# A change to a kernel

A Trainium2 kernel in raw Bass. Each change is traced through the code before it is run; then its result is given, and at the end why.

## The inputs

The reference program's inputs, by name, type and shape:

~~~text
L0_attn_x: float32 [2, 1024, 512]
L0_attn_w_qkv: float32 [768, 512]
L0_attn_b_qkv: float32 [768]
L0_attn_w_o: float32 [512, 512]
L0_attn_b_o: float32 [512]
L0_ffn_W: float32 [512, 512]
L0_ffn_lora_A: float32 [32, 512]
L0_ffn_lora_B: float32 [512, 32]
L0_ffn_magnitude: float32 [512]
L1_attn_w_qkv: float32 [768, 512]
L1_attn_b_qkv: float32 [768]
L1_attn_w_o: float32 [512, 256]
L1_attn_b_o: float32 [512]
L1_ffn_W_base: float32 [512, 512]
L1_ffn_b_base: float32 [512]
L1_ffn_W_router: float32 [8, 512]
L1_ffn_lora_A: float32 [8, 16, 512]
L1_ffn_lora_B: float32 [8, 512, 16]
~~~

## The kernel

This version passes the check below. Parts that the changes do not touch are left out, as marked.

~~~python
import itertools
from contextlib import ExitStack
import numpy as np
import concourse.bass as bass
from concourse import mybir
F32 = mybir.dt.float32
F32R = mybir.dt.float32r
BF16 = mybir.dt.bfloat16
U32 = mybir.dt.uint32
ALU = mybir.AluOpType
ACT = mybir.ActivationFunctionType
AX = mybir.AxisListType
P = 128
BATCH, SEQ, D = 2, 1024, 512
NT = SEQ // P
KC = D // P
HALF = 512
EPS = 1e-5
EXPERTS, RANK = 8, 16
ER = EXPERTS * RANK
NEG = -1e30
SHIFT_DELAY = 3
class Attention:
    def __init__(self, name, q_heads, kv_heads, dim, scale, row_tiles, rope, ahead, slack):
        self.name, self.dim, self.scale, self.rope = name, dim, scale, rope
        self.row_tiles = row_tiles
        self.tile_rows = P // row_tiles
        self.unit_heads = 2 * row_tiles
        self.ahead = ahead
        self.slack = slack
        self.units = q_heads // self.unit_heads
        self.kv_heads = kv_heads
        self.grouped = q_heads != kv_heads
        self.q_feats, self.kv_feats = q_heads * dim, kv_heads * dim
# ... lines 35 to 44 left out
        self.lag = 2 if row_tiles == 2 else 3
        self.chunks = 2 * self.units
        self.steps = [(c, j, max(HALF * c, P * j), HALF * (c + 1) - max(HALF * c, P * j))
                      for c in range(2) for j in range(4 * c + 4)]
        self.last_step = [3, len(self.steps) - 1]
# ... lines 50 to 52 left out
    def kv_head(self, u, r, i):
        return 2 * (u // 2) + r if self.grouped else 2 * u + i
    def score_rows(self, r, n):
        return slice(self.tile_rows * r, self.tile_rows * r + n)
# ... lines 57 to 67 left out
        self.diagonal = [j >= 4 * c for c, j, _, _ in self.steps]
        self.masks_before = [sum(len(ev) for ev, d in zip(self.events[:k], self.diagonal) if d)
                             for k in range(len(self.steps) + 1)]
    def step_of(self, e):
        u, n = divmod(e, self.unit_events)
        return u * len(self.steps) + max(k for k in range(len(self.steps)) if self.events_before[k] <= n)
    def probs_at(self, u, k, r, i):
        e = u * self.unit_events + self.events_before[k]
        w = self.steps[k][3]
        if self.row_tiles == 1:
            return e, i, 0
        if 2 * w <= HALF:
            return e, r, i * w
        return e + i, r, 0
# ... lines 82 to 92 left out
        self.max_ops_to = list(itertools.accumulate(len(m[3]) for m in self.max_banks))
        self.unit_max_ops = self.max_ops_to[-1]
# ... lines 95 to 99 left out
    def feature_order(self):
        q = []
        for u in range(self.units):
            for i in range(2):
                for r in range(self.row_tiles):
                    q.append(self.q_head(u, r, i))
        q = (np.array(q)[:, None] * self.dim + np.arange(self.dim)).reshape(-1)
        return np.concatenate([q, np.arange(self.q_feats, self.feats)])
    def q_head(self, u, r, i):
        group = 2 * (u // 2) + r
        return 4 * group + 2 * (u % 2) + i if self.grouped else 2 * u + i
    def output_order(self):
        heads = [self.q_head(u, r, i) for u in range(self.units) for r, i in self.heads]
        return (np.array(heads)[:, None] * self.dim + np.arange(self.dim)).reshape(-1)
    def plan_ring(self):
        ns = len(self.steps)
# ... lines 116 to 120 left out
        def wanted(units_done):
            behind = max(0, 1 - units_done / catch_up) * (per * self.ahead - start)
            return int(per * (self.ahead + units_done) - behind)
        self.ring_at = [[[] for _ in range(self.slots)] for _ in range(total + self.lag + 4)]
        self.ring_first = []
        width = [s[3] for s in self.steps]
        done, due_m = 0, []
        def push(dst, upto):
            nonlocal done
            while done < min(upto, len(banks)):
                u, n = banks[done]
                dst.append(("max", u, n))
                for x in due_m:
                    x[1] -= 1
                while due_m and due_m[0][1] <= 0:
                    dst.append(("shift", *due_m.pop(0)[0]))
                if n + 1 in self.max_banks_of:
                    due_m.append([(u, self.max_banks_of.index(n + 1)), SHIFT_DELAY])
                done += 1
# ... lines 140 to 155 left out
        self.ring = self.ring_first + [x for step in self.ring_at for slot in step for x in slot]
        self.ring_len = len(self.ring)
        self.norm_at = [i for i, item in enumerate(self.ring) if item[0] == "norm"]
# ... lines 159 to 161 left out
LN_RANK = {FFN_A: 0, QKV0: 1, FFN_B: 2, MOE_A: 3, QKV1: 4, MOE_B: 5}
UPD_RANK = {FFN_A: 0, WO0: 1, FFN_B: 2, MOE_A: 3, WO1: 4, MOE_B: 5}
BIAS_RANK = {WO0: 0, MOE_A: 1, WO1: 2, MOE_B: 3}
MOE_RANK = {MOE_A: 0, MOE_B: 1}
CHAINS = [[FFN_A, QKV0], [WO0, FFN_B, MOE_A, QKV1], [WO1, MOE_B]]
ATT = {QKV0: A0, QKV1: A1}
WO_ATT = {WO0: A0, WO1: A1}
HOME = {FFN_A: "E", QKV0: "O", WO0: "O", FFN_B: "E", MOE_A: "X", QKV1: "O", WO1: "E", MOE_B: "O"}
class Signal:
    def __init__(self, nc, ctx, name, per_seq):
        self.sem = ctx.enter_context(nc.semaphore(name))
        self.per_seq = per_seq
    def at(self, b, n):
        return b * self.per_seq + n
def build(nc, x_in, rope_cos, rope_sin, W, scratch, out):
    ctx = ExitStack()
    with ctx:
        def sb(name, shape, dt=F32):
            return ctx.enter_context(nc.sbuf_tensor(name, shape, dt))
        def signal(name, per_seq):
            return Signal(nc, ctx, name, per_seq)
        def wait(eng, sig, b, n):
            if b > 0 or n > 0:
                eng.wait_ge(sig.sem, sig.at(b, n))
        x = sb("x", [P, NT, D])
        features = sb("features", [P, KC * SEQ])
# ... lines 188 to 202 left out
        expert_no = sb("expert_no", [P, EXPERTS])
        minus_half = sb("minus_half", [P, 1])
        stats = sb("stats", [P, 2, 6])
        mv = sb("mv", [P, 3, 2])
        var_eps = sb("var_eps", [P, 3, 1])
        rstd = sb("rstd", [P, 3, 1])
        top = sb("top", [P, 8])
        top_at = sb("top_at", [P, 8], U32)
        top_atf = sb("top_atf", [P, 2])
        route = sb("route", [P, 8])
        gate = sb("gate", [P, 2, EXPERTS])
        maxes = sb("maxes", [P, 2, 2, 4, NT])
        shifts = sb("shifts", [P, 2, 32], F32R)
        shiftT = sb("shiftT", [32, 2, P])
        heads_raw = sb("heads_raw", [P, 2, HALF])
        hw_mem = sb("hw_mem", [P, 4, P])
        hw = [hw_mem[:, i, :] for i in range(2)]
        hwT = [hw_mem[:, 2 + i, :] for i in range(2)]
        inv_sum = sb("inv_sum", [P, 16])
        work = probs.rearrange("p n c q -> p (n c q)")
        at = [0]
        def carve(n):
            at[0] += n
            return work[:, at[0] - n:at[0]]
        xn = [carve(D) for _ in range(2)]
        qkv = [carve(768) for _ in range(3)]
        rot = [carve(640) for _ in range(2)]
        rc = carve(640)
        rs = carve(640)
        assert at[0] <= 6144
        eff_mem = features[:, 0:KC * D]
        eff = eff_mem.rearrange("p (k n) -> p k n", k=KC)
        whl_raw = features[:, 2048:2048 + KC * (ER + EXPERTS)].rearrange("p (k n) -> p k n", k=KC)
        ones = features[:, 2600:2728]
        dora_a = features[0:32, 2728:3240]
        dora_b = features[0:32, 3240:3752]
        magnitude = heads_raw[:, 0, :]
        dora_sq = work[:, 1024:3072].rearrange("p (k n) -> p k n", k=KC)
# ... lines 241 to 245 left out
        def weights(st, part):
            n = ATT[st].feats if st in ATT else D
            kc = 2 if st == WO1 else KC
            return regions[HOME[st]][part][:, 0:kc * n].rearrange("p (k n) -> p k n", k=kc)
        def q_stack(a, t):
            return features[:, 2048 * (t % 2):2048 * (t % 2) + 4 * a.q_feats].rearrange("p (h w) -> p h w", w=4 * a.dim)
        def k_stack(a, t):
            mem = (heads_raw[:, t % 2, :] if a is A0 else features[:, 2048 * (t % 2) + 1024:2048 * (t % 2) + 2048])
            return mem.rearrange("p (h w) -> p h w", w=4 * a.dim)
        def queries(a, u):
            n = a.first_block + 2 * u
            return ops[:, n:n + 2, :].rearrange("p n s -> p (n s)").rearrange("p (c i s) -> p c i s", c=2, i=2)
        def keys(a, u, i):
            return ops[:, a.first_block + a.q_blocks + (u // 2 if a.grouped else 2 * u + i), :]
        def values(a):
            w = a.dim + 1
            return v_mem[:, 0:NT * 8 * w].rearrange("p (t h w) -> p t h w", t=NT, h=8)
        bank = ctx.enter_context(nc.psum_tensor("bank", [P, 8, 512], F32))
# ... lines 264 to 266 left out
        def piece_bank(m, t):
            return bank[:, (6 if t < 4 else 0) + m % 2, :]
        scores = bank[:, 0:4, :]
        ring = [bank[:, 4, :], bank[:, 5, :], bank[:, 7, :]]
# ... lines 271 to 274 left out
        staged = {n: ctx.enter_context(nc.semaphore(f"staged_{n}")) for n in ("wqkv0", "wo0", "base", "wqkv1", "wo1")}
        s_early = ctx.enter_context(nc.semaphore("tables_loaded"))
        s_w = ctx.enter_context(nc.semaphore("biases_loaded"))
        s_scratch = ctx.enter_context(nc.semaphore("dora_weight_stored"))
        s_ffn_in = ctx.enter_context(nc.semaphore("ffn_inputs_loaded"))
        s_eff = {n: ctx.enter_context(nc.semaphore(f"eff_{n}")) for n in
# ... lines 281 to 286 left out
        def chunks_before(st):
            return sum(chunks_of[:st])
# ... lines 289 to 306 left out
        hwT_ready = signal("hwT_ready", 2 * NT)
        qs = {}
        for st, a in ATT.items():
            n = a.name
# ... lines 311 to 317 left out
            s["constants"] = signal(f"{n}_stack_constants", 6)
            s["v_ones"] = signal(f"{n}_v_ones", 1)
            s["v"] = signal(f"{n}_v_ready", NT)
            s["piece"] = signal(f"{n}_pieces_turned", a.pieces * NT)
            s["evA"] = signal(f"{n}_pieces_ready", a.pieces * NT)
            s["shift_rows"] = [signal(f"{n}_shift_rows{i}", 16 * a.shift_loads * a.units) for i in range(2)]
            s["ring_full"] = signal(f"{n}_ring_full", a.ring_len)
            s["max_done"] = signal(f"{n}_max_done", a.units * a.unit_max_ops)
            s["shift_step"] = signal(f"{n}_shift_step", 3 * a.units)
            s["shift"] = signal(f"{n}_shift_ready", a.chunks)
            s["shiftT"] = signal(f"{n}_shiftT_ready", a.chunks)
            ne = a.units * a.unit_events
            s["scored"] = signal(f"{n}_scores_ready", ne)
            s["exp"] = signal(f"{n}_exp_done", ne)
            s["masked"] = signal(f"{n}_masked", a.units * a.masks_before[-1])
            s["pv"] = signal(f"{n}_values_done", a.units * len(a.steps))
            s["raw"] = signal(f"{n}_heads_raw", a.chunks)
            s["inv"] = signal(f"{n}_inverse_sum", a.chunks)
            s["normed"] = signal(f"{n}_heads_ready", a.chunks)
            qs[st] = s
        def normed(st, b, eng):
            eng.wait_ge(qs[st]["normed"].sem, qs[st]["normed"].at(b, ATT[st].chunks))
        block = ctx.enter_context(nc.Block())
        items = [[(st, t) for st in chain for t in range(NT)] for chain in CHAINS]
        @block.sync
        def _(sp):
            sp.dma_start(dora_a, W["ffn_a"]).then_inc(s_ffn_in, 16)
            sp.dma_start(dora_b, W["ffn_b"]).then_inc(s_ffn_in, 16)
            sp.dma_start(eff, W["ffn_w"].rearrange("(k p) n -> p k n", p=P)).then_inc(s_ffn_in, 16)
            sp.dma_start(magnitude, W["mag"].partition_broadcast(P)).then_inc(s_ffn_in, 16)
            def load_x(b):
                for t in range(NT):
                    wait(sp, x_stored[t], b, 0)
                    sp.dma_start(x[:, t, :], x_in[b, t * P:(t + 1) * P, :]).then_inc(x_loaded[t].sem, 16)
            def store_x(b):
                for t in range(NT):
                    sp.wait_ge(x_new.sem, x_new.at(b, UPD_RANK[MOE_B] * NT + t + 1))
                    sp.dma_start(out[b, t * P:(t + 1) * P, :], x[:, t, :]).then_inc(x_stored[t].sem, 16)
            def load_tables():
                sp.dma_start(cos2[:, :, :], rope_cos.rearrange("(t p) c -> p t c", p=P)).then_inc(s_early, 16)
                sp.dma_start(sin2[:, :, :], rope_sin.rearrange("(t p) c -> p t c", p=P)).then_inc(s_early, 16)
                sp.dma_start(whl_raw, W["hl"].rearrange("(k p) n -> p k n", p=P)).then_inc(s_early, 16)
            def load_biases():
                for dst, src in ((bx[WO0], W["bo0"]), (bx[WO1], W["bo1"]), (bx[MOE_A], W["bbase"])):
                    sp.dma_start(dst[:, :], src.partition_broadcast(P)).then_inc(s_w, 16)
                sp.dma_start(wlora[:, :], W["lora_b"]).then_inc(s_w, 16)
            def load_weights(b, st):
                name = {QKV0: "wqkv0", QKV1: "wqkv1", WO0: "wo0", WO1: "wo1", MOE_A: "base", MOE_B: "base"}.get(st, "dora")
                if name in staged:
                    sp.wait_ge(staged[name], 16)
                sp.dma_start(weights(st, 1).bitcast(F32), scratch[name].rearrange("(k p) n -> p k n", p=P)
                             ).then_inc(w_loaded[st].sem, 16)
                if st in ATT:
                    sp.dma_start(bqkv[:, :], W["bqkv0" if st == QKV0 else "bqkv1"].partition_broadcast(P)
                                 ).then_inc(bqkv_loaded.sem, 16)
            def after(b, st):
                wait(sp, prod_ready, b, (st + 1) * NT)
            def load_shifts(b, st, u, c):
                a, s = ATT[st], qs[st]
                sp.wait_ge(s["shiftT"].sem, s["shiftT"].at(b, 2 * u + c + 1))
                n = 4 * a.unit_heads
                for part in range(2):
                    for r in range(a.row_tiles):
                        row, at = a.tile_rows * r + a.part_rows + part, part * n + 8 * r
                        sp.dma_start(queries(a, u)[row:row + 1, c, :, :].bitcast(F32).rearrange("o i (t s) -> o (i t) s", s=P),
                                     shiftT[at:at + 8, c, :]).then_inc(s["shift_rows"][c].sem, 16)
            def attention(b, st):
                a, s = ATT[st], qs[st]
                for u in range(a.units):
                    load_shifts(b, st, u, 0)
                    load_shifts(b, st, u, 1)
                    if st == QKV0 and u in (3, 5):
                        sp.wait_ge(s["pv"].sem, s["pv"].at(b, (u - 1) * len(a.steps)))
                        load_weights(b, FFN_B if u == 3 else MOE_A)
            def stage(name):
                sp.dma_start(scratch[name], W[name]).then_inc(staged[name], 16)
# ... lines 394 to 424 left out
        def _(pe):
# ... lines 426 to 431 left out
            for k in range(KC):
                pe.wait_ge(s_eff["sq"], k + 1)
                last = mm(bank[:, 4, :], ones, dora_sq[:, k, :], start=(k == 0), stop=(k == KC - 1))
            last.then_inc(s_eff["norm"], 1)
            def turn_x(b, st, t):
                n = st * NT + t
# ... lines 438 to 442 left out
                else:
                    pe.wait_ge(xn_ready.sem, xn_ready.at(b, LN_RANK[st] * NT + t + 1))
                    src, kc = xn[n % 2], KC
                wait(pe, xT_ready, b, n - 1)
                for k in range(kc):
                    last = nc.tensor.transpose(turn[n % 2][:, k * P:(k + 1) * P], src[:, k * P:(k + 1) * P], identf[:])
                last.then_inc(turned.sem, 1)
            def begin(b, st, t):
                n = st * NT + t
                pe.wait_ge(xT_ready.sem, xT_ready.at(b, n + 1))
                if n >= 2:
                    st2, t2 = divmod(n - 2, NT)
                    read, m = (qs[st2]["qkv"], t2 + 1) if st2 in ATT else (x_new, UPD_RANK[st2] * NT + t2 + 1)
                    wait(pe, read, b, m)
                else:
                    wait(pe, x_new, b, n - 1)
                return n
            def three_passes(dst, n, hi, lo, lora=False, between=None):
                x_hi, x_lo = xT[:, n % 2, 0, :, :], xT[:, n % 2, 1, :, :]
                kc = hi.shape[1]
                for k in range(kc):
                    mm(dst, x_hi[:, k, :], hi[:, k, :], start=(k == 0), stop=False)
                    mm(dst, x_hi[:, k, :], lo[:, k, :], start=False, stop=False)
                    last = mm(dst, x_lo[:, k, :], hi[:, k, :], start=False, stop=(k == kc - 1 and not lora))
                    if between is not None:
                        between()
                return last
# ... lines 470 to 482 left out
            def router(b, st, t):
                n = begin(b, st, t)
                three_passes(prod[n % 2][:, 1, 0:ER + EXPERTS], n, whl[:, 0, :, :], whl[:, 1, :, :]
                             ).then_inc(hl_ready.sem, 1)
            def turn_hw(b, st, t):
                n, r = st * NT + t, MOE_RANK[st] * NT + t
                pe.wait_ge(hw_ready.sem, hw_ready.at(b, r + 1))
                nc.tensor.transpose(prod[n % 2][:, 1, 256:256 + P], hw[r % 2], identf[:]).then_inc(hw_turned.sem, 1)
            def lora(b, st, t):
                n, r = st * NT + t, MOE_RANK[st] * NT + t
                pe.wait_ge(hwT_ready.sem, hwT_ready.at(b, r + 1))
                mm(prod[n % 2][:, 0, :], hwT[r % 2], wlora[:, :], start=False, stop=True).then_inc(prod_ready.sem, 1)
            def turn_piece(b, st, t, n):
# ... lines 496 to 504 left out
                for k in range(4):
                    blk = 4 * n + k
                    rows, h = (q_stack(a, t), blk) if blk < a.q_blocks else (k_stack(a, t), blk - a.q_blocks)
                    src = rows[:, a.row_tiles * h:a.row_tiles * (h + 1), :].rearrange("p h w -> p (h w)")
                    last = nc.tensor.transpose(dst[:, k * P:(k + 1) * P], src, identf[:])
                last.then_inc(s["piece"].sem, 1)
            def ring_item(b, st, i):
                a, s = ATT[st], qs[st]
                kind, u, n = a.ring[i]
                dst = ring[i % 3]
                if i >= 3:
                    ring_free(b, st, i)
                elif i == 0:
                    pe.wait_ge(s["qkv"].sem, s["qkv"].at(b, NT))
                    pe.wait_ge(s["evA"].sem, s["evA"].at(b, 4 * a.pieces))
                if kind == "max":
                    t, kp, w, heads_in, diag = a.max_banks[n]
                    if u == 0:
                        pe.wait_ge(s["evA"].sem, s["evA"].at(b, a.pieces * (t + 1)))
                    for h, (r, hi) in enumerate(heads_in):
                        rows = a.score_rows(r, a.part_rows)
                        last = mm(dst[:, h * w:(h + 1) * w], queries(a, u)[rows, t // 4, hi, t % 4 * P:(t % 4 + 1) * P],
                                  keys(a, u, hi)[rows, HALF * kp:HALF * kp + w], start=True, stop=True)
                elif kind == "shift":
                    m = 8 * a.unit_heads
                    pe.wait_ge(s["shift"].sem, s["shift"].at(b, 2 * u + n + 1))
                    last = nc.tensor.transpose(dst[0:m, 0:P], shifts[:, n, 0:m].bitcast(F32), identf[:])
                else:
                    c = 2 * u + n
                    pe.wait_ge(s["raw"].sem, s["raw"].at(b, c + 1))
                    for j in range(4):
                        last = nc.tensor.transpose(dst[:, j * P:(j + 1) * P],
                                                   heads_raw[:, c % 2, j * P:(j + 1) * P], identf[:])
                last.then_inc(s["ring_full"].sem, 1)
            def ring_free(b, st, i):
                a, s = ATT[st], qs[st]
                kind, u, n = a.ring[i - 3]
                read, m = {"max": (s["max_done"], u * a.unit_max_ops + a.max_ops_to[n]), "shift": (s["shiftT"], 2 * u + n + 1),
                           "norm": (s["normed"], 2 * u + n + 1)}[kind]
                pe.wait_ge(read.sem, read.at(b, m))
            def chain(b, its):
                for i in range(len(its) + 6):
                    if i < len(its):
                        turn_x(b, *its[i])
                    if 2 <= i < len(its) + 2 and its[i - 2][0] in MOE_RANK:
                        turn_hw(b, *its[i - 2])
                    if 1 <= i < len(its) + 1 and its[i - 1][0] in MOE_RANK:
                        router(b, *its[i - 1])
                    if 2 <= i < len(its) + 2 and its[i - 2][0] in MOE_RANK:
                        lora(b, *its[i - 2])
                    todo = []
                    if 5 <= i < len(its) + 5 and its[i - 5][0] in ATT:
                        st, t = its[i - 5]
                        todo = list(range(ATT[st].pieces))
                    def next_piece():
                        if todo:
                            turn_piece(b, st, t, todo.pop(0))
                    if 1 <= i < len(its) + 1:
                        product(b, *its[i - 1], between=next_piece)
                    if 5 <= i < len(its) + 5 and its[i - 5][0] in ATT:
                        while todo:
                            next_piece()
                        for n in range(ATT[st].begun.get(t - 1, 0), ATT[st].begun.get(t, 0)):
                            ring_item(b, st, n)
            def attention(b, st):
                a, s = ATT[st], qs[st]
                ns = len(a.steps)
                v = values(a)
                count = {"ring": a.begun[NT - 1]}
                def ring_items(n):
                    for i in range(count["ring"], count["ring"] + n):
                        ring_item(b, st, i)
                    count["ring"] += n
# ... lines 578 to 600 left out
                def value(g):
# ... lines 602 to 604 left out
                    if a.diagonal[k_]:
                        pe.wait_ge(s["masked"].sem, s["masked"].at(b, u * a.masks_before[-1] + a.masks_before[k_ + 1]))
                    pe.wait_ge(s["exp"].sem, s["exp"].at(b, u * a.unit_events + a.events_before[k_ + 1]))
                    if j == 0 and ch >= 1:
                        pe.wait_ge(s["raw"].sem, s["raw"].at(b, ch))
                    for h, (r, i) in enumerate(a.heads):
                        e, n, first = a.probs_at(u, k_, r, i)
# ... lines 612 to 638 left out
        def _(dve):
            V = nc.vector
# ... lines 641 to 653 left out
            def normalise(b, st, t):
                if st not in LN_RANK:
                    return
                n = LN_RANK[st] * NT + t
                dve.wait_ge(ln_rstd.sem, ln_rstd.at(b, n + 1))
                wait(dve, turned, b, st * NT + t - 1)
                V.tensor_scalar(xn[t % 2], x[:, t, :], mv[:, n % 3, 0:1], rstd[:, n % 3, :],
                                ALU.subtract, ALU.mult).then_inc(xn_ready.sem, 1)
            def turned_lo(b, st, t):
                n = st * NT + t
                kc = chunks_of[st]
                dve.wait_ge(xT_hi_ready.sem, xT_hi_ready.at(b, n + 1))
                V.tensor_tensor(xT[:, n % 2, 1, 0:kc, :], turn[n % 2][:, 0:kc * P].rearrange("p (k c) -> p k c", k=kc),
                                xT[:, n % 2, 0, 0:kc, :].bitcast(F32), ALU.subtract).then_inc(xT_ready.sem, 1)
# ... lines 668 to 696 left out
                def link(ins):
                    step[0] += 1
                    ins.then_inc(route_step.sem, 1)
                    dve.wait_ge(route_step.sem, route_step.at(b, step[0]))
# ... lines 701 to 711 left out
            def weigh(b, st, t):
                n, r = st * NT + t, MOE_RANK[st] * NT + t
                V.tensor_tensor(gate[:, 0, :], gate[:, 0, :], gate[:, 1, :], ALU.add).then_inc(gate_sum.sem, 1)
                dve.wait_ge(gate_sum.sem, gate_sum.at(b, r + 1))
                wait(dve, hw_turned, b, r - 1)
                V.tensor_tensor(hw[r % 2].rearrange("p (e r) -> p e r", e=EXPERTS),
                                prod[n % 2][:, 1, 0:ER].rearrange("p (e r) -> p e r", e=EXPERTS),
                                gate[:, 0, :].unsqueeze(2).to_broadcast([P, EXPERTS, RANK]), ALU.mult
                                ).then_inc(hw_ready.sem, 1)
            def rope_cos_part(b, st, t):
                a, s = ATT[st], qs[st]
                if a.rope:
                    dve.wait_ge(s["qkv"].sem, s["qkv"].at(b, t + 1))
                    V.tensor_tensor(rc.rearrange("p (h d) -> p h d", d=16),
                                    qkv[t % 3][:, 0:a.qk_feats].rearrange("p (h d) -> p h d", d=16),
                                    cos2[:, t, :].unsqueeze(1).to_broadcast([P, a.qk_feats // 16, 16]), ALU.mult
                                    ).then_inc(s["cos"].sem, 1)
            def rope_sum(b, st, t):
                a, s = ATT[st], qs[st]
                if a.rope:
                    dve.wait_ge(s["cos"].sem, s["cos"].at(b, t + 1))
                    dve.wait_ge(s["sin"].sem, s["sin"].at(b, t + 1))
                    if t >= 2:
                        dve.wait_ge(s["lo"].sem, s["lo"].at(b, t - 1))
                    V.tensor_tensor(rot[t % 2], rc, rs, ALU.add).then_inc(s["roped"].sem, 1)
            def begin_chain(b, its):
                statistics(b, *its[0])
                statistics(b, *its[1])
                normalise(b, *its[0])
            def chain(b, its):
                for i in range(len(its) + 4):
                    if i + 2 < len(its):
                        statistics(b, *its[i + 2])
                    if i + 1 < len(its):
                        normalise(b, *its[i + 1])
                    if i < len(its):
                        turned_lo(b, *its[i])
                    if 3 <= i < len(its) + 3 and its[i - 3][0] in ATT:
                        rope_sum(b, *its[i - 3])
                    if 2 <= i < len(its) + 2:
                        epilogue(b, *its[i - 2])
                        if its[i - 2][0] in ATT:
                            rope_cos_part(b, *its[i - 2])
                    if 1 <= i < len(its) + 1 and its[i - 1][0] in MOE_RANK:
                        routing(b, *its[i - 1])
                        weigh(b, *its[i - 1])
            def attention(b, st):
                a, s = ATT[st], qs[st]
                masked = 0
                for i, (kind, u, n) in enumerate(a.ring):
                    src = ring[i % 3]
                    dve.wait_ge(s["ring_full"].sem, s["ring_full"].at(b, i + 1))
                    if kind == "max":
                        t, kp, w, heads_in, diag = a.max_banks[n]
                        for h, head in enumerate(heads_in):
                            dst = maxes[:, u % 2, kp, a.heads.index(head), t:t + 1]
                            part = src[:, h * w:(h + 1) * w]
                            if diag:
                                if masked >= 3:
                                    u3, k3 = divmod(masked - 3, len(a.masked_ops))
                                    dve.wait_ge(s["max_done"].sem,
                                                s["max_done"].at(b, u3 * a.unit_max_ops + a.masked_ops[k3] + 1))
                                V.tensor_tensor_reduce(unused[:, masked % 3, 0:w], part, causal[:, HALF - w:], 1.0, NEG,
                                                       ALU.add, ALU.max, dst).then_inc(s["max_done"].sem, 1)
                                masked += 1
                            else:
                                V.tensor_reduce(dst, part, AX.X, ALU.max).then_inc(s["max_done"].sem, 1)
                        if n + 1 in a.max_banks_of:
                            shift_parts(b, st, u, a.max_banks_of.index(n + 1))
                    elif kind == "shift":
                        m = 8 * a.unit_heads
                        if u >= 1:
                            sr = s["shift_rows"][n]
                            dve.wait_ge(sr.sem, sr.at(b, 16 * a.shift_loads * u))
                        V.tensor_copy(shiftT[0:m, n, :], src[0:m, 0:P]).then_inc(s["shiftT"].sem, 1)
                    else:
                        c = 2 * u + n
                        nh, d = a.unit_heads, a.dim
                        blocks = src.rearrange("p (g r) -> p g r", r=a.head_rows)
                        wait(dve, s["normed"], b, c)
                        V.reciprocal(inv_sum[:, 0:4 * nh].unsqueeze(2), blocks[:, :, d:d + 1]).then_inc(s["inv"].sem, 1)
                        dve.wait_ge(s["inv"].sem, s["inv"].at(b, c + 1))
                        width = a.q_feats
                        dst = features[:, :].rearrange("p (t f) -> p t f", f=D)[
                            :, 4 * n:4 * n + 4, u * nh * d:(u + 1) * nh * d].rearrange("p t (h d) -> p t h d", h=nh)
                        V.tensor_tensor(dst, src.rearrange("p (t h r) -> p t h r", t=4, h=nh)[:, :, :, 0:d],
                                        inv_sum[:, 0:4 * nh].rearrange("p (t h) -> p t h", t=4).unsqueeze(3)
                                        .to_broadcast([P, 4, nh, d]), ALU.mult).then_inc(s["normed"].sem, 1)
            def shift_parts(b, st, u, c):
                a, s = ATT[st], qs[st]
                nh, m = a.unit_heads, a.unit_heads * 4
                mx = maxes[:, u % 2, 0, 0:nh, 4 * c:4 * c + 4]
                dve.wait_ge(s["max_done"].sem, s["max_done"].at(b, u * a.unit_max_ops + a.max_ops_to[a.max_banks_of[c] - 1]))
                if c == 1:
                    V.tensor_tensor(mx, mx, maxes[:, u % 2, 1, 0:nh, 4:8], ALU.max).then_inc(s["shift_step"].sem, 1)
                    dve.wait_ge(s["shift_step"].sem, s["shift_step"].at(b, 3 * u + 2))
                hi = shifts[:, c, 0:m].rearrange("p (h t) -> p h t", h=nh)
                lo = shifts[:, c, m:2 * m].rearrange("p (h t) -> p h t", h=nh)
                V.tensor_scalar(hi, mx, -1.0, None, ALU.mult).then_inc(s["shift_step"].sem, 1)
                dve.wait_ge(s["shift_step"].sem, s["shift_step"].at(b, 3 * u + 1 + 2 * c))
                V.scalar_tensor_tensor(lo, mx, -1.0, hi.bitcast(F32), ALU.mult, ALU.subtract).then_inc(s["shift"].sem, 1)
            V.memset(minus_half[:], -0.5).then_inc(s_const.sem, 1)
            V.memset(ones, 1.0).then_inc(s_const.sem, 1)
            V.memset(heads, 0.0).then_inc(s_const.sem, 1)
            dve.wait_ge(s_ffn_in, 64)
            for k in range(KC):
                dve.wait_ge(s_eff["ab"], k + 1)
                V.tensor_tensor(eff[:, k, :], bank[:, k, :], eff[:, k, :], ALU.add).then_inc(s_eff["sum"], 1)
            for k in range(KC):
                dve.wait_ge(s_eff["sum"], k + 1)
                V.tensor_tensor(dora_sq[:, k, :], eff[:, k, :], eff[:, k, :], ALU.mult).then_inc(s_eff["sq"], 1)
            begin_chain(0, items[0])
            dve.wait_ge(s_eff["sqrt"], 1)
            V.reciprocal(dora_inv, dora_norm).then_inc(s_eff["inv"], 1)
            dve.wait_ge(s_eff["inv"], 1)
            V.scalar_tensor_tensor(dora_scale, dora_inv, 0.5, magnitude, ALU.mult, ALU.mult
                                   ).then_inc(s_eff["scale"], 1)
            dve.wait_ge(s_eff["scale"], 1)
            for k in range(KC):
                V.tensor_tensor(eff[:, k, :], eff[:, k, :], dora_scale, ALU.mult).then_inc(s_eff["ready"], 1)
            for k in range(KC):
                dve.wait_ge(w_hi_ready.sem, k + 1)
# ... lines 834 to 850 left out
        def _(act):
            A = nc.scalar
            act.wait_ge(s_early, 16 * 3)
            A.copy(whl[:, 0, :, :], whl_raw).then_inc(s_eff["router_parts"], 1)
            act.wait_ge(s_eff["norm"], 1)
            A.activation(dora_norm, bank[:, 4, :], ACT.Sqrt).then_inc(s_eff["sqrt"], 1)
            for k in range(KC):
                act.wait_ge(s_eff["ready"], k + 1)
                A.copy(weights(FFN_A, 0)[:, k, :], eff[:, k, :]).then_inc(w_hi_ready.sem, 1)
            def copy_turned(b, st, t):
                n = st * NT + t
                kc = chunks_of[st]
                act.wait_ge(turned.sem, turned.at(b, n + 1))
                A.copy(xT[:, n % 2, 0, 0:kc, :], turn[n % 2][:, 0:kc * P].rearrange("p (k c) -> p k c", k=kc)
                       ).then_inc(xT_hi_ready.sem, 1)
            def split_chunk(b, st, k):
                if k == 0:
                    ld = w_loaded[st]
                    act.wait_ge(ld.sem, ld.at(b if st != FFN_A else b - 1, 16))
                A.copy(weights(st, 0)[:, k, :], weights(st, 1)[:, k, :].bitcast(F32)).then_inc(w_hi_ready.sem, 1)
            def gate_exp(b, st, t):
                r = MOE_RANK[st] * NT + t
                act.wait_ge(route_step.sem, route_step.at(b, 9 * r + 2))
                A.activation(route[:, 1:2], route[:, 0:1], ACT.Exp).then_inc(route_exp.sem, 1)
            def copy_hw(b, st, t):
                n, r = st * NT + t, MOE_RANK[st] * NT + t
                act.wait_ge(hw_turned.sem, hw_turned.at(b, r + 1))
                A.copy(hwT[r % 2], prod[n % 2][:, 1, 256:256 + P]).then_inc(hwT_ready.sem, 1)
            def high_parts(b, st, t):
                a, s = ATT[st], qs[st]
                ready = s["roped"] if a.rope else s["qkv"]
                act.wait_ge(ready.sem, ready.at(b, t + 1))
                if t >= 2:
                    act.wait_ge(s["piece"].sem, s["piece"].at(b, a.pieces * (t - 1)))
                else:
                    act.wait_ge(s["constants"].sem, s["constants"].at(b, 6))
                src = rot[t % 2] if a.rope else qkv[t % 3]
                d = a.dim
# ... lines 889 to 891 left out
                A.copy(k_stack(a, t)[:, :, 0:2 * a.dim].rearrange("p h (m d) -> p h m d", m=2).bitcast(F32R),
                       src[:, a.q_feats:a.qk_feats].rearrange("p (h d) -> p h d", d=a.dim).unsqueeze(2)
                       .to_broadcast([P, a.kv_heads, 2, a.dim])).then_inc(s["hi"].sem, 1)
            def evacuate(b, st, t, n):
                a, s = ATT[st], qs[st]
                m = a.pieces * t + n
                act.wait_ge(s["piece"].sem, s["piece"].at(b, m + 1))
                src = piece_bank(m, t)
                if 4 * n < a.q_blocks:
                    first = a.first_block + 4 * n
                    dst = (ops[:, first:first + 4, :].rearrange("p n s -> p (n s)")
                           .rearrange("p (u c i s) -> p u c i s", u=2, c=2, i=2)[:, :, t // 4, :, t % 4 * P:(t % 4 + 1) * P])
                    src = src.rearrange("p (u i s) -> p u i s", u=2, i=2)
                else:
                    first = a.first_block + 4 * n
                    dst = ops[:, first:first + 4, t * P:(t + 1) * P]
                    src = src.rearrange("p (k s) -> p k s", k=4)
                A.copy(dst, src).then_inc(s["evA"].sem, 1)
            def chain(b, its):
                for i in range(len(its) + 7):
                    if i < len(its):
                        copy_turned(b, *its[i])
                        st, t = its[i]
                        nb, nst = (b, st + 1) if st < MOE_B else (b + 1, FFN_A)
                        if nb < BATCH and nst != WO0 and 2 <= t < 2 + chunks_of[nst]:
                            split_chunk(nb, nst, t - 2)
                    if 2 <= i < len(its) + 2 and its[i - 2][0] in MOE_RANK:
                        copy_hw(b, *its[i - 2])
                    if 5 <= i < len(its) + 5 and its[i - 5][0] in ATT:
                        for n in range(ATT[its[i - 5][0]].pieces):
                            evacuate(b, *its[i - 5], n)
                    if 1 <= i < len(its) + 1 and its[i - 1][0] in MOE_RANK:
                        gate_exp(b, *its[i - 1])
                    if 3 <= i < len(its) + 3 and its[i - 3][0] in ATT:
                        high_parts(b, *its[i - 3])
            def attention(b, st):
                a, s = ATT[st], qs[st]
                ns = len(a.steps)
                for g in range(a.units * ns + a.lag + 2):
                    for c in range(2):
                        e = g - a.lag - 1 - a.last_step[c]
                        if e >= 0 and e % ns == 0 and e // ns < a.units:
                            ch = 2 * (e // ns) + c
                            act.wait_ge(s["pv"].sem, s["pv"].at(b, e + a.last_step[c] + 1))
                            if ch >= 2:
                                act.wait_ge(s["ring_full"].sem, s["ring_full"].at(b, a.norm_at[ch - 2] + 1))
                            A.copy(heads_raw[:, ch % 2, :], heads).then_inc(s["raw"].sem, 1)
                    if st == QKV0 and ns <= g < ns + KC:
                        split_chunk(b, WO0, g - ns)
                    if g < a.units * ns:
                        u, k_ = divmod(g, ns)
                        for n, (_, cols) in enumerate(a.events[k_]):
                            e = u * a.unit_events + a.events_before[k_] + n
                            act.wait_ge(s["scored"].sem, s["scored"].at(b, e + 1))
                            if e >= 6:
                                act.wait_ge(s["pv"].sem, s["pv"].at(b, a.step_of(e - 6) + 1))
                            A.activation(probs[:, e % 6, :, 0:cols], scores[:, 2 * (e % 2):2 * (e % 2) + 2, 0:cols],
                                         ACT.Exp, scale=a.scale).then_inc(s["exp"].sem, 1)
            for b in range(BATCH):
                chain(b, items[0])
                attention(b, QKV0)
                chain(b, items[1])
                attention(b, QKV1)
                chain(b, items[2])
        @block.gpsimd
        def _(pool):
            G = nc.gpsimd
            def mask_tile(tile, fill_first, op, fill, i):
                G.memset(tile[:, :], fill_first).then_inc(s_pool.sem, 1)
                pool.wait_ge(s_pool.sem, i)
                return G.affine_select(out=tile[:, :], in_=tile[:, :], compare_op=op, fill=fill, base=0,
                                       pattern=[[-1, P]], channel_multiplier=1)
            mask_tile(identf, 0.0, ALU.not_equal, 1.0, 1).then_inc(s_const.sem, 1)
            G.memset(causal[:, :], 0.0).then_inc(s_pool.sem, 1)
            pool.wait_ge(s_pool.sem, 2)
            G.affine_select(out=causal[:, HALF - P:], in_=causal[:, HALF - P:], compare_op=ALU.is_ge, fill=NEG, base=0,
                            pattern=[[-1, P]], channel_multiplier=1).then_inc(s_const.sem, 1)
            G.iota(expert_no[:], pattern=[[1, EXPERTS]], base=0, channel_multiplier=0,
                   allow_small_or_imprecise_dtypes=True).then_inc(s_const.sem, 1)
            pool.wait_ge(s_const.sem, 6)
            def split_chunk(b, st, k):
                n = chunks_before(st) + k + 1
                hi, lo = weights(st, 0)[:, k, :], weights(st, 1)[:, k, :]
                pool.wait_ge(w_hi_ready.sem, w_hi_ready.at(b, n))
                G.tensor_tensor(lo, lo.bitcast(F32), hi.bitcast(F32), ALU.subtract).then_inc(w_ready.sem, 1)
            def rstd_of(b, st, t):
                if st not in LN_RANK:
                    return
                n = LN_RANK[st] * NT + t
                pool.wait_ge(ln_mv.sem, ln_mv.at(b, n + 1))
                G.tensor_scalar(var_eps[:, n % 3, :], mv[:, n % 3, 1:2], EPS, None, ALU.add).then_inc(ln_eps.sem, 1)
                pool.wait_ge(ln_eps.sem, ln_eps.at(b, n + 1))
                G.tensor_tensor(rstd[:, n % 3, :], var_eps[:, n % 3, :], minus_half[:, :], ALU.pow
                                ).then_inc(ln_rstd.sem, 1)
            def bias_x(b, st, t):
                if st not in BIAS_RANK:
                    return
                if st in LN_RANK:
                    pool.wait_ge(xn_ready.sem, xn_ready.at(b, LN_RANK[st] * NT + t + 1))
                else:
                    pool.wait_ge(x_new.sem, x_new.at(b, (UPD_RANK[st] - 1) * NT + t + 1))
                G.tensor_tensor(x[:, t, :], x[:, t, :], bx[st][:, :], ALU.add).then_inc(x_biased.sem, 1)
            def rope(b, st, t):
# ... lines 995 to 997 left out
                n = a.qk_feats // 16
                pool.wait_ge(s["qkv"].sem, s["qkv"].at(b, t + 1))
                src = qkv[t % 3][:, 0:a.qk_feats]
                if t >= 1:
                    pool.wait_ge(s["roped"].sem, s["roped"].at(b, t))
                for im in range(2):
                    o = rs.rearrange("p (h d c) -> p h d c", d=8, c=2)[:, :, :, im]
# ... lines 1005 to 1008 left out
            def copy_v(b, st, t):
                a, s = ATT[st], qs[st]
                pool.wait_ge(s["qkv"].sem, s["qkv"].at(b, t + 1))
                v = values(a)
                if t == 0:
                    G.memset(v[:, :, :, a.dim:a.dim + 1], 1.0).then_inc(s["v_ones"].sem, 1)
                G.tensor_copy(v[:, t, :, 0:a.dim],
                              qkv[t % 3][:, a.qk_feats:a.feats].rearrange("p (h d) -> p h d", h=8)
                              ).then_inc(s["v"].sem, 1)
            def stack_constants(b, st):
                a, s = ATT[st], qs[st]
                if st == QKV0:
                    if b == 0:
                        pool.wait_ge(s_eff["router_parts"], 2)
                        pool.wait_ge(s_scratch, 16)
                    else:
                        pool.wait_ge(turned.sem, turned.at(b - 1, (WO1 + 1) * NT))
                else:
                    pool.wait_ge(turned.sem, turned.at(b, (WO0 + 1) * NT))
                for t in range(2):
                    k = k_stack(a, t)
# ... lines 1030 to 1032 left out
            def low_parts(b, st, t):
                a, s = ATT[st], qs[st]
                pool.wait_ge(s["hi"].sem, s["hi"].at(b, t + 1))
                src = rot[t % 2] if a.rope else qkv[t % 3]
                q, k = q_stack(a, t), k_stack(a, t)
                G.tensor_tensor(q[:, :, a.dim:2 * a.dim].bitcast(F32R), src[:, 0:a.q_feats].rearrange("p (h d) -> p h d", d=a.dim),
                                q[:, :, 0:a.dim], ALU.subtract)
                G.tensor_tensor(k[:, :, 2 * a.dim:a.part_rows].bitcast(F32R),
                                src[:, a.q_feats:a.qk_feats].rearrange("p (h d) -> p h d", d=a.dim),
                                k[:, :, 0:a.dim], ALU.subtract).then_inc(s["lo"].sem, 1)
            def chain(b, its):
                rstd_of(b, *its[0])
                rstd_of(b, *its[1])
                for i in range(len(its) + 7):
                    if i + 2 < len(its):
                        rstd_of(b, *its[i + 2])
                    if i < len(its):
                        st, t = its[i]
                        nb, nst = (b, st + 1) if st < MOE_B else (b + 1, FFN_A)
                        if nb < BATCH and nst != WO0 and 2 <= t < 2 + chunks_of[nst]:
                            split_chunk(nb, nst, t - 2)
                        if st in ATT and t == 0:
                            stack_constants(b, st)
                    if i < len(its):
                        bias_x(b, *its[i])
                    if 2 <= i < len(its) + 2 and its[i - 2][0] in ATT:
                        rope(b, *its[i - 2])
                        copy_v(b, *its[i - 2])
                    if 4 <= i < len(its) + 4 and its[i - 4][0] in ATT:
                        low_parts(b, *its[i - 4])
            def attention(b, st):
                a, s = ATT[st], qs[st]
                ns = len(a.steps)
                for g in range(a.units * ns):
                    u, k_ = divmod(g, ns)
                    if st == QKV0 and ns <= g < ns + KC:
                        split_chunk(b, WO0, g - ns)
                    if not a.diagonal[k_]:
                        continue
                    w = a.steps[k_][3]
                    for n, (_, cols) in enumerate(a.events[k_]):
                        e = u * a.unit_events + a.events_before[k_] + n
                        pool.wait_ge(s["exp"].sem, s["exp"].at(b, e + 1))
                        p = probs[:, e % 6, :, 0:cols].rearrange("p n (i q) -> p n i q", q=w)[:, :, :, 0:P]
                        pattern = [[0, 2], [0, cols // w], [1, P]] if cols > w else [[0, 2], [1, P]]
                        if cols == w:
                            p = probs[:, e % 6, :, 0:P]
                        G.affine_select(out=p, in_=p, compare_op=ALU.is_ge, fill=0.0, base=0,
                                        pattern=pattern, channel_multiplier=-1
                                        ).then_inc(s["masked"].sem, 1)
            pool.wait_ge(s_eff["router_parts"], 1)
            G.tensor_tensor(whl[:, 1, :, :], whl_raw, whl[:, 0, :, :].bitcast(F32), ALU.subtract
                            ).then_inc(s_eff["router_parts"], 1)
            for b in range(BATCH):
                chain(b, items[0])
                attention(b, QKV0)
                if b == 0:
                    pool.wait_ge(s_w, 16 * 4)
                    pool.wait_ge(s_eff["half_bias"], 1)
                chain(b, items[1])
                attention(b, QKV1)
                chain(b, items[2])
_INS = ["L0_attn_x", "L0_attn_w_qkv", "L0_attn_b_qkv", "L0_attn_w_o", "L0_attn_b_o", "L0_ffn_W", "L0_ffn_lora_A",
        "L0_ffn_lora_B", "L0_ffn_magnitude", "L1_attn_w_qkv", "L1_attn_b_qkv", "L1_attn_w_o", "L1_attn_b_o",
        "L1_ffn_W_base", "L1_ffn_b_base", "L1_ffn_W_router", "L1_ffn_lora_A", "L1_ffn_lora_B"]
def kernel(**inputs):
# ... lines 1099 to 1121 left out
    w = {n[:-5]: nc.dram_tensor(n, v.shape, F32, kind="ExternalInput").ap() for n, v in arrays.items()}
    scratch = {n: nc.dram_tensor(f"staging_{n}", w[n].shape if n in w else (D, D), F32, kind="Internal").ap()
               for n in ("wqkv0", "wo0", "base", "wqkv1", "wo1", "dora")}
    out = nc.dram_tensor("out_dram", (BATCH, SEQ, D), F32, kind="ExternalOutput").ap()
# ... lines 1126 to 1129 left out
~~~

## The check

Each version is built for the chip and then run in the instruction-level simulator with its race detector on. The run must end, and the outputs must be finite and agree with the reference within bounds. A version can fail by a data race, a semaphore race, a deadlock, NaN or inf, wrong values, a read of memory that it has not written, or a refusal by the build. The simulator fills memory that was never written with NaN and refuses most reads of bytes that still belong to an earlier tile.

## Change 1, to the kernel above

~~~diff
--- before.py
+++ after.py
@@ -218,7 +218,8 @@
         hw_mem = sb("hw_mem", [P, 4, P])
         hw = [hw_mem[:, i, :] for i in range(2)]
         hwT = [hw_mem[:, 2 + i, :] for i in range(2)]
-        inv_sum = sb("inv_sum", [P, 16])
+        inv_sum = sb("inv_sum", [P, 2, 16])
+        heads_tok = sb("heads_tok", [P, 2, 256])
         work = probs.rearrange("p n c q -> p (n c q)")
         at = [0]
         def carve(n):
@@ -333,6 +334,7 @@
             s["pv"] = signal(f"{n}_values_done", a.units * len(a.steps))
             s["raw"] = signal(f"{n}_heads_raw", a.chunks)
             s["inv"] = signal(f"{n}_inverse_sum", a.chunks)
+            s["tok"] = signal(f"{n}_heads_by_token", a.chunks)
             s["normed"] = signal(f"{n}_heads_ready", a.chunks)
             qs[st] = s
         def normed(st, b, eng):
@@ -539,9 +541,13 @@
             def ring_free(b, st, i):
                 a, s = ATT[st], qs[st]
                 kind, u, n = a.ring[i - 3]
-                read, m = {"max": (s["max_done"], u * a.unit_max_ops + a.max_ops_to[n]), "shift": (s["shiftT"], 2 * u + n + 1),
-                           "norm": (s["normed"], 2 * u + n + 1)}[kind]
-                pe.wait_ge(read.sem, read.at(b, m))
+                if kind == "max":
+                    pe.wait_ge(s["max_done"].sem, s["max_done"].at(b, u * a.unit_max_ops + a.max_ops_to[n]))
+                elif kind == "shift":
+                    pe.wait_ge(s["shiftT"].sem, s["shiftT"].at(b, 2 * u + n + 1))
+                else:
+                    pe.wait_ge(s["inv"].sem, s["inv"].at(b, 2 * u + n + 1))
+                    pe.wait_ge(s["tok"].sem, s["tok"].at(b, 2 * u + n + 1))
             def chain(b, its):
                 for i in range(len(its) + 6):
                     if i < len(its):
@@ -788,15 +794,8 @@
                         c = 2 * u + n
                         nh, d = a.unit_heads, a.dim
                         blocks = src.rearrange("p (g r) -> p g r", r=a.head_rows)
-                        wait(dve, s["normed"], b, c)
-                        V.reciprocal(inv_sum[:, 0:4 * nh].unsqueeze(2), blocks[:, :, d:d + 1]).then_inc(s["inv"].sem, 1)
-                        dve.wait_ge(s["inv"].sem, s["inv"].at(b, c + 1))
-                        width = a.q_feats
-                        dst = features[:, :].rearrange("p (t f) -> p t f", f=D)[
-                            :, 4 * n:4 * n + 4, u * nh * d:(u + 1) * nh * d].rearrange("p t (h d) -> p t h d", h=nh)
-                        V.tensor_tensor(dst, src.rearrange("p (t h r) -> p t h r", t=4, h=nh)[:, :, :, 0:d],
-                                        inv_sum[:, 0:4 * nh].rearrange("p (t h) -> p t h", t=4).unsqueeze(3)
-                                        .to_broadcast([P, 4, nh, d]), ALU.mult).then_inc(s["normed"].sem, 1)
+                        wait(dve, s["normed"], b, c - 1)
+                        V.reciprocal(inv_sum[:, c % 2, 0:4 * nh].unsqueeze(2), blocks[:, :, d:d + 1]).then_inc(s["inv"].sem, 1)
             def shift_parts(b, st, u, c):
                 a, s = ATT[st], qs[st]
                 nh, m = a.unit_heads, a.unit_heads * 4
@@ -927,7 +926,20 @@
             def attention(b, st):
                 a, s = ATT[st], qs[st]
                 ns = len(a.steps)
-                for g in range(a.units * ns + a.lag + 2):
+                def heads_by_token(g):
+                    for c in range(2):
+                        e = g - a.lag - 2 - a.last_step[c]
+                        if e >= 0 and e % ns == 0 and e // ns < a.units:
+                            ch = 2 * (e // ns) + c
+                            i = a.norm_at[ch]
+                            act.wait_ge(s["ring_full"].sem, s["ring_full"].at(b, i + 1))
+                            if ch >= 2:
+                                act.wait_ge(s["normed"].sem, s["normed"].at(b, ch - 1))
+                            nh, d = a.unit_heads, a.dim
+                            A.copy(heads_tok[:, ch % 2, :].rearrange("p (t h d) -> p t h d", t=4, h=nh),
+                                   ring[i % 3].rearrange("p (t h r) -> p t h r", t=4, h=nh)[:, :, :, 0:d]
+                                   ).then_inc(s["tok"].sem, 1)
+                for g in range(a.units * ns + a.lag + 3):
                     for c in range(2):
                         e = g - a.lag - 1 - a.last_step[c]
                         if e >= 0 and e % ns == 0 and e // ns < a.units:
@@ -947,6 +959,10 @@
                                 act.wait_ge(s["pv"].sem, s["pv"].at(b, a.step_of(e - 6) + 1))
                             A.activation(probs[:, e % 6, :, 0:cols], scores[:, 2 * (e % 2):2 * (e % 2) + 2, 0:cols],
                                          ACT.Exp, scale=a.scale).then_inc(s["exp"].sem, 1)
+                            if n == 0:
+                                heads_by_token(g)
+                    else:
+                        heads_by_token(g)
             for b in range(BATCH):
                 chain(b, items[0])
                 attention(b, QKV0)
@@ -1060,14 +1076,28 @@
                         copy_v(b, *its[i - 2])
                     if 4 <= i < len(its) + 4 and its[i - 4][0] in ATT:
                         low_parts(b, *its[i - 4])
+            def normalise_heads(b, st, u, n):
+                a, s = ATT[st], qs[st]
+                c, nh, d = 2 * u + n, a.unit_heads, a.dim
+                pool.wait_ge(s["inv"].sem, s["inv"].at(b, c + 1))
+                pool.wait_ge(s["tok"].sem, s["tok"].at(b, c + 1))
+                dst = features[:, :].rearrange("p (t f) -> p t f", f=D)[
+                    :, 4 * n:4 * n + 4, u * nh * d:(u + 1) * nh * d].rearrange("p t (h d) -> p t h d", h=nh)
+                G.tensor_tensor(dst, heads_tok[:, c % 2, :].rearrange("p (t h d) -> p t h d", t=4, h=nh),
+                                inv_sum[:, c % 2, 0:4 * nh].rearrange("p (t h) -> p t h", t=4).unsqueeze(3)
+                                .to_broadcast([P, 4, nh, d]), ALU.mult).then_inc(s["normed"].sem, 1)
             def attention(b, st):
                 a, s = ATT[st], qs[st]
                 ns = len(a.steps)
-                for g in range(a.units * ns):
+                for g in range(a.units * ns + a.lag + 5):
                     u, k_ = divmod(g, ns)
                     if st == QKV0 and ns <= g < ns + KC:
                         split_chunk(b, WO0, g - ns)
-                    if not a.diagonal[k_]:
+                    for c in range(2):
+                        e = g - a.lag - 3 - a.last_step[c]
+                        if e >= 0 and e % ns == 0 and e // ns < a.units:
+                            normalise_heads(b, st, e // ns, c)
+                    if u >= a.units or not a.diagonal[k_]:
                         continue
                     w = a.steps[k_][3]
                     for n, (_, cols) in enumerate(a.events[k_]):
~~~

### Trace

1. Hunks in order.
- `inv_sum` becomes [P, 2, 16]; `heads_tok` [P, 2, 256] is new.
- `s["tok"]` is new, with `a.chunks` per sequence.
- `ring_free`: for a "norm" item PE waits on `inv` and `tok` in place of `normed`.
- DVE attention: the multiply and its `inv` wait go. The reciprocal stays, writes slot `c % 2`, and waits for `normed` at c - 1.
- ACT attention: `heads_by_token(g)` copies `ring[i % 3]` (bank 4, 5 or 7) into `heads_tok`. The range grows by one.
- Pool attention: `normalise_heads` multiplies into `features` and increments `normed`. The range grows to `a.units * ns + a.lag + 5`.

2. Shapes. For A0 the 768-feature `qkv`, `qk_feats` of 640 and 8 kv heads give dim 16, q_feats 512, unit_heads 4 and 8 units. A slot of `heads_tok` needs 4*4*16 = 256, and `inv_sum` needs 4*4 = 16. For A1, `kc = 2 if st == WO1` gives 256 query features; with row_tiles 1, unit_heads is 2. Eight query heads give dim 32, so 4*2*32 = 256 and 8 sums. Both fit. The ring view gives r = 512/16 = 32 or 512/8 = 64, wider than d + 1. The growth is 2048 + 64 bytes per partition; the total cannot be formed because lines 188 to 202 are left out.

3. Operand rules. Could Pool now touch PSUM? Its operands are `heads_tok`, `inv_sum` and `features`, all SBUF. The PSUM read is an ACT copy with fp32 output to SBUF, which ACT may do. Legal on both engines.

4. `heads_tok` reuse. Chunk 0 and chunk 1 write slots 0 and 1 without a wait. Chunk 2 writes slot 0 after `normed` at 1, so Pool has finished chunk 0. Chunk 15 waits for 14, so chunk 13 is finished. Between stages, Pool's last reads raise `normed` to 16 before the WO0 product can use the heads, if `turn_x` calls `normed(...)`; those lines, 438 to 442, are left out. The printed helper waits for all chunks, and ACT's later `copy_turned` waits on `turned`. Nothing printed opens a hole.

5. `inv_sum` reuse. `wait(dve, s["normed"], b, c - 1)`: at b = 0, c = 0 and 1 pass -1 and 0, so there is no wait, and both slots are fresh. At c = 2 the wait is 1, which covers chunk 0. At b = 1, c = 0 the target is 16 - 1 = 15: chunk 14 of the former sequence, the last reader of slot 0, is done. c = 1 targets 16, covering chunk 15. The Pool read waits on `inv` at c + 1 before it reads. The removed DVE self-wait belonged to the removed multiply, so no same-engine read is left bare.

6. Semaphore owners. `inv` is raised by DVE only, `tok` by ACT only, `normed` now by Pool only, each once per chunk. PE's `ring_free` takes 2u + n + 1 for both, matching c + 1. No mixed increments on one semaphore.

7. Trip counts for A0, ns = 4 + 8 = 12, lag 2, last_step [3, 11]. ACT copies raw heads for chunk 0 at g = 6, tokens at g = 7; Pool multiplies at g = 8. For chunk 1 these are 14, 15, 16. Chunk 15 has e = 84 and last step 11: raw at g = 98, tokens at 99, Pool at 100. The ranges end at 96 + 2 + 3 = 101 and 96 + 2 + 5 = 103, exclusive. All 16 are reached. In the tail `u >= a.units` skips the masks before any `events` access. For A1 lag is 3, and the same offsets reach `+ lag + 1` for ACT and `+ lag + 2` for Pool, inside both ranges.

8. Can the waits close a cycle? ACT at g = 7 issues its first activation and then waits for `ring_full` of the norm item. PE must place that item without needing ACT's later exps. The placement is made in `plan_ring`, and `attention` on PE is also left out, so this cannot be settled by hand. On Pool, the wait at g = 8 stands before step 8's masks and needs ACT only through g = 7 and DVE's reciprocal; DVE's own wait reaches back two chunks. No printed line closes a cycle, yet the ACT wait remains a possible hang.

9. `features` write. Does Pool write where PE still reads stacks? Pool waits for `tok`, ACT for `ring_full` of the norm item, and PE issued that item after `evA` at `4 * a.pieces`, with later pieces awaited by the max items. The old DVE write hung on the same `ring_full`, so the chain to the new writer is complete through `tok`.

10. The ring bank itself. The norm item fills all 512 columns of `ring[i % 3]`. Its readers are now two. DVE runs `dve.wait_ge(s["ring_full"].sem, s["ring_full"].at(b, i + 1))` and then `V.reciprocal(..., blocks[:, :, d:d + 1])`. ACT runs `act.wait_ge(s["ring_full"].sem, s["ring_full"].at(b, i + 1))` and then `A.copy(..., ring[i % 3]...[:, :, :, 0:d])`. Is there an order between them? For ch >= 2 ACT also waits for `normed` at ch - 1, which is chunk ch - 2 and says nothing of this chunk's reciprocal. DVE waits for `normed` at c - 1, again two chunks back. Neither `inv` at c + 1 is awaited by ACT nor `tok` at c + 1 by DVE; only PE and Pool wait for both, afterwards.

11. Do two reads matter? The columns are disjoint (0:d against d), but bank and all four quadrants are the same. The Trainium skill, on PSUM bank collisions, states that a ScalarE read and a VectorE read of one bank and quadrant at once raise `PSUM_COLLISION`, even at disjoint columns, and that colliding reads return mostly wrong data. Before the change one engine did both reads of the item in turn. For chunk 0, i = `norm_at[0]`: both engines may be parked on `ring_full` at i + 1 and start together when PE's last transpose increments it. Chunk 7 and chunk 15 have the same pattern.

12. Could timing or a queue part them? ACT may arrive late because its wait stands behind an activation, and DVE may be behind on max items. Both are schedules, with no semaphore to fix them. Other printed shared banks are ordered: `turned_lo` waits for `xT_hi_ready` after ACT's read of `turn`, and `copy_hw` follows `hw_turned`, which follows `hw_ready` from DVE.

13. Weighing. The slots, counts and trip ranges hold. The ACT wait inside the step rests on unseen ring placement and is only possible as a hang. The fault visible in printed lines is the unordered pair of ACT and DVE reads of one PSUM bank on every norm item. The expected first failure is a bank conflict on the first chunk; the doubt is whether the detector counts two reads, since neither access writes.

Verdict before the run: it fails with a data race (chance of passing: 40 in 100).

### Result

The version failed with a data race.

~~~text
PsumBankConflict: PSUM bank conflict (core 0): Activation READ(bank) and the earlier DVE READ(bank) both use PSUM bank 7, partitions 0-31, and nothing orders them: the earlier instruction is DVE instruction #269 and engine Activation is only synchronized with DVE instructions through #266.
Prior Instruction I-10098 : DVE Reciprocal wait:S[rot_ring_full]>=72 out=[dt.float32@inv_sum_set:[[32, 128], [1, 16]]] in=[dt.float32@bank_set+3600:[[4096, 128], [32, 16]]]  update:S[rot_inverse_sum]++1
Current Instruction I-14891 : ACT TensorCopy wait:S[rot_ring_full]>=72 out=[dt.float32@heads_tok_set:[[512, 128], [1, 256]]] in=[dt.float32@bank_set+3584:[[4096, 128], [32, 16], [1, 16]]]  update:S[rot_heads_by_token]++1
~~~

## Trying a fix

Step 10 found this pair: both instructions wait for `rot_ring_full` at 72, so i = 71 and bank 7; offsets 3600 and 3584 are sums and heads. ACT knows DVE only through #266, not reciprocal #269. `heads_by_token` must wait for this chunk's `inv`.

~~~diff
--- before.py
+++ after.py
@@ -934,4 +934,5 @@
                             i = a.norm_at[ch]
                             act.wait_ge(s["ring_full"].sem, s["ring_full"].at(b, i + 1))
+                            act.wait_ge(s["inv"].sem, s["inv"].at(b, ch + 1))
                             if ch >= 2:
                                 act.wait_ge(s["normed"].sem, s["normed"].at(b, ch - 1))
~~~

`inv` at `ch + 1` is raised by the reciprocal itself, so ACT's read follows it on every norm item; PE still waits for both before refilling the bank. The new risk is a cycle, but that reciprocal needs only earlier ring items and `normed` at c - 1, two chunks back. No count or space changes. A fault on left-out lines that the conflict hid remains possible, though passing is likelier. Chance of passing: 84 in 100.

The patched version passed the check.

The run confirms that the added `inv` wait orders the two reads and closes no cycle in the simulator; the patched version was not run on a chip. The patch cures the fault and keeps the copy on ACT and the multiply on Pool; ACT now also waits until DVE has done that chunk's reciprocal. The forecast's "needs only earlier ring items" is too narrow: the reciprocal also waits for `ring_full` at i + 1, its own item, as ACT already did.

## Why change 1 failed

The rule comes from the message and from the Trainium skill on PSUM bank collisions: two engines may not use one bank and quadrant at the same time, even when both only read. In the original kernel, DVE made both reads of the item, one after the other, and ACT did not read it. Reads that overlap on a chip raise the collision error and mostly return wrong data. This version was not run on a chip.

The trace in hindsight. The forecast was right; steps 10 and 11 decided it. The result settles step 13's doubt: the checker does count two reads.

Step 5 is false in two places. "both slots are fresh" fails for A1 at b = 0, since A0's chunks 14 and 15 used them. "chunk 14 of the former sequence, the last reader of slot 0" fails too: the last reader before A0 at b = 1 is A1's chunk 6. The `normed` helper, which waits for all chunks of a stage, could cover that crossover, but its callers are not printed.

Steps 4 and 9 lean on left-out lines, and step 8 left a possible hang open. The patched version keeps that `ring_full` wait and ended in the simulator.

To carry over. When a second engine comes to read or write a PSUM bank in a quadrant that another engine uses, check for waits that order the two accesses with each other, because a shared producer wait and a later join by the next writer do not.
